# A change to a kernel

A Trainium2 kernel in raw Bass. Each change is traced through the code before it is run; then its result is given, and at the end why.

## The inputs

From the reference program:

~~~python
kernel_name = 'mk_hybrid_d1_jaxref_r8_64bb93'
~~~

The reference program's inputs, by name, type and shape:

~~~text
L0_attn_a_x: float32 [8, 512, 128]
L0_attn_a_Wq: float32 [128, 128]
L0_attn_a_Wk: float32 [128, 128]
L0_attn_a_Wv: float32 [128, 128]
L0_attn_a_Wb: float32 [16, 128]
L0_attn_a_Wo: float32 [128, 128]
L0_attn_a_conv_q: float32 [128, 4]
L0_attn_a_conv_k: float32 [128, 4]
L0_attn_a_conv_v: float32 [128, 4]
L0_attn_a_o_norm_w: float32 [8]
L0_attn_b_Wq: float32 [128, 128]
L0_attn_b_Wk: float32 [128, 128]
L0_attn_b_Wv: float32 [128, 128]
L0_attn_b_Wo: float32 [128, 128]
L0_attn_b_bo: float32 [128]
L0_ffn_Wg: float32 [128, 8]
L0_ffn_W1: float32 [8, 128, 256]
L0_ffn_W2: float32 [8, 256, 128]
~~~

## The kernel

This version passes the check below. Parts that the changes do not touch are left out, as marked.

~~~python
from contextlib import ExitStack
import concourse.bass as bass
from concourse import mybir
F32 = mybir.dt.float32
ALU = mybir.AluOpType
ACT = mybir.ActivationFunctionType
AX_X = mybir.AxisListType.X
B, L, D = 8, 512, 128
H, HD = 16, 8
KC = 4
E, FF = 8, 256
CH = 64
NCH = L // CH
NT = B * CH
J = NT // 128
NB = CH // 2
FC = FF // 128
HV = HD + 1
NP = H // 2
LN_EPS, DELTA_EPS, LIN_EPS = 1e-5, 1e-6, 1e-5
QSCALE = float(HD) ** -0.5
def due(count):
    return not isinstance(count, int) or count > 0
def held(eng, count):
    return count if isinstance(count, int) else eng.snap(eng.to_reg(count))
def bc(ap, axis, n):
    ap = ap.unsqueeze(axis)
    shape = list(ap.shape)
    shape[axis] = n
    return ap.to_broadcast(shape)
def build(nc, d, out):
    with ExitStack() as ctx:
        def sb(name, shape):
            return ctx.enter_context(nc.sbuf_tensor(name, shape, F32))
        def sem(name):
            return ctx.enter_context(nc.semaphore(name))
        ident = sb("ident", [128, 128])
# ... lines 38 to 40 left out
        state_mask = sb("state_mask", [128, H, HV])
        head_mask = sb("head_mask", [128, HD])
        wqkv = sb("wqkv", [128, 3, D])
        conv = sb("conv", [128, 3, KC, D])
        wtap = sb("wtap", [128, 3, KC, D])
        wbeta = sb("wbeta", [128, H])
        wo_a = sb("wo_a", [128, D])
# ... lines 48 to 56 left out
        w2 = sb("w2", [128, E, FC, D])
        eps_ln = sb("eps_ln", [128, 1])
        eps_on = sb("eps_on", [128, 1])
        one_col = sb("one_col", [128, 1])
        x_in = sb("x_in", [128, J, D])
        bn6 = sb("bn6", [128, J, 6])
        mv = sb("mv", [128, J, 2])
# ... lines 64 to 68 left out
        beta_T = sb("beta_T", [H, NT])
        sq = sb("sq", [128, 2, NT])
        rqk = sb("rqk", [128, 2, NT])
        pin = sb("pin", [128, 3, HD, CH])
        beta_p = sb("beta_p", [128, CH])
        q_p = sb("q_p", [128, HD, CH])
        k_p = sb("k_p", [128, HD, CH])
        nkb = sb("nkb", [128, HD, CH])
        prod_mem = sb("prod_mem", [128, CH * HD * HV])
        prod = prod_mem[:].rearrange("p (t m e) -> p t m e", t=CH, m=HD)
        u = sb("u", [128, NB, 2, HD])
        hist_mem = sb("hist_mem", [128, (NB + 1) * HD * HD * 3])
        hist = hist_mem[:].rearrange("p (n m d s) -> p n m d s", n=NB + 1, m=HD, d=HD)
        dots = sb("dots", [128, 2, NB, HD])
        ng = sb("ng", [128, NB])
        nqk = sb("nqk", [128, NB])
        oq_mem = sb("oq_mem", [128, NB * HD * HD])
        oq = oq_mem[:].rearrange("p (n m d) -> p n m d", n=NB, m=HD)
        ofix = sb("ofix", [128, NB, HD])
        o_p = sb("o_p", [128, HD, CH])
        o_T = sb("o_T", [128, NT])
        osq = sb("osq", [128, NT])
# ... lines 91 to 132 left out
        x3 = oq_mem[:, 2 * NT:3 * NT].rearrange("p (j d) -> p j d", j=J)
        bank = ctx.enter_context(nc.psum_tensor("bank", [128, 8, 512], F32))
        TB, QB, KB, MB, XB, ZB, YB = 0, 1, 2, 3, 4, 5, 7
        s_qkv = nc.dram_tensor("s_qkv", [3, B, D, CH], F32, kind="Internal").ap()
        s_beta = nc.dram_tensor("s_beta", [B, H, CH], F32, kind="Internal").ap()
        s_o = nc.dram_tensor("s_o", [B, H, HD, CH], F32, kind="Internal").ap()
        s_x = nc.dram_tensor("s_x", [NCH, 128, J * D], F32, kind="Internal").ap()
        go, w_loaded, taps_ready = sem("go"), sem("w_loaded"), sem("taps_ready")
        pool_ready = sem("pool_ready")
# ... lines 142 to 146 left out
        beta_ready, silu_ready = sem("beta_ready"), sem("silu_ready")
        squared, norms, norm_max = sem("squared"), sem("norms"), sem("norm_max")
        norm_log, norm_ready, qk_ready = sem("norm_log"), sem("norm_ready"), sem("qk_ready")
        qkv_stored, pairs_loaded = sem("qkv_stored"), sem("pairs_loaded")
        pairs_taken, dot_ready = sem("pairs_taken"), sem("dot_ready")
        scal_ready, step, o_part = sem("scal_ready"), sem("step"), sem("o_part")
        o_ready, o_stored, o_loaded = sem("o_ready"), sem("o_stored"), sem("o_loaded")
        o_squared, o_norms, o_log = sem("o_squared"), sem("o_norms"), sem("o_log")
        o_rnorm, on_ready, o_projected = sem("o_rnorm"), sem("on_ready"), sem("o_projected")
        xr_loaded = sem("xr_loaded")
# ... lines 157 to 172 left out
        lin_transposed, linT_ready, lin_projected = sem("lin_transposed"), sem("linT_ready"), sem("lin_projected")
        x3_ready = sem("x3_ready")
        psum_inv = sem("psum_inv")
        WEIGHTS = [(ident, d["ident"]), (wqkv, d["wqkv"]), (conv, d["conv"]), (wbeta, d["wbeta"]),
                   (ones_block, d["ones_block"]), (wo_a, d["wo_a"]), (onorm, d["onorm"]), (wg, d["wg"]),
                   (lower, d["lower"]), (w1, d["w1"]), (w2, d["w2"]), (causal, d["causal"]),
                   (state_mask, d["state_mask"]), (head_mask, d["head_mask"]), (wqk_b, d["wqk_b"]),
                   (wv_b, d["wv_b"]), (wo_b, d["wo_b"]), (bo_row, d["bo_row"])]
        ALL_W = 16 * len(WEIGHTS)
        block = ctx.enter_context(nc.Block())
        @block.sync
        def _(sp):
            def load_x(c):
                taken = held(sp, J * c)
                sp.wait_ge(go, 1)
                if due(taken):
                    sp.wait_ge(xn_ready, taken)
                sp.dma_start(x_in[:].rearrange("p j d -> p (j d)"), d["x"][c]).then_inc(x_loaded, 16)
            def pairs(c):
                one, two, three = held(sp, c + 1), held(sp, 2 * (c + 1)), held(sp, 3 * (c + 1))
                read, stored, taken = held(sp, 16 * 4 * c), held(sp, 16 * 4 * (c + 1)), held(sp, 5 * c)
                sp.wait_ge(go, 1)
                sp.wait_ge(qk_ready, two)
                sp.wait_ge(silu_ready, three)
                sp.wait_ge(beta_ready, one)
                if due(read):
                    sp.wait_ge(pairs_loaded, read)
                for z in range(3):
                    sp.dma_start(s_qkv[z].rearrange("b p t -> p b t"),
                                 qkv[:, z, :].rearrange("p (b t) -> p b t", b=B)).then_inc(qkv_stored, 16)
                sp.dma_start(s_beta.rearrange("b h t -> h b t"),
                             beta_T[:].rearrange("h (b t) -> h b t", b=B)).then_inc(qkv_stored, 16)
                sp.wait_ge(go, 1)
                sp.wait_ge(qkv_stored, stored)
                if due(taken):
                    sp.wait_ge(pairs_taken, taken)
                for z in range(3):
                    sp.dma_start(pin[:, z].rearrange("p d t -> p (d t)"),
                                 s_qkv[z].rearrange("b (h d) t -> (b h) (d t)", h=H)).then_inc(pairs_loaded, 16)
                sp.dma_start(beta_p[:], s_beta.rearrange("b h t -> (b h) t")).then_inc(pairs_loaded, 16)
            def heads_out(c):
                last, this, stored = held(sp, c), held(sp, c + 1), held(sp, 16 * (c + 1))
                sp.wait_ge(go, 1)
                sp.wait_ge(o_ready, this)
                sp.dma_start(s_o.rearrange("b h m t -> (b h) (m t)"),
                             o_p[:].rearrange("p m t -> p (m t)")).then_inc(o_stored, 16)
                sp.wait_ge(go, 1)
                if due(last):
                    sp.wait_ge(x1_ready, last)
                sp.dma_start(x_r[:].rearrange("p j d -> p (j d)"), d["x"][c]).then_inc(xr_loaded, 16)
                sp.wait_ge(go, 1)
                sp.wait_ge(o_stored, stored)
                if due(last):
                    sp.wait_ge(on_ready, last)
                sp.dma_start(o_T[:].rearrange("p (b t) -> p b t", b=B),
                             s_o.rearrange("b h m t -> (h m) b t")).then_inc(o_loaded, 16)
            def store_mid(c):
                this = held(sp, c + 1)
                sp.wait_ge(go, 1)
                sp.wait_ge(x2_ready, this)
                sp.dma_start(s_x[c], x2[:].rearrange("p j d -> p (j d)")).then_inc(x2_stored, 16)
            def load_mid(c):
                last, stored = held(sp, c), held(sp, 16 * (c + 1))
                sp.wait_ge(go, 1)
                sp.wait_ge(x2_stored, stored)
                if due(last):
                    sp.wait_ge(x3_ready, last)
                sp.dma_start(x_b[:].rearrange("p j d -> p (j d)"), s_x[c]).then_inc(xb_loaded, 16)
# ... lines 241 to 246 left out
            for dst, src in WEIGHTS:
                sp.dma_start(dst[:], src).then_inc(w_loaded, 16)
            load_x(1)
            pairs(0)
            load_x(2)
            pairs(1)
            heads_out(0)
            load_x(3)
            pairs(2)
            store_mid(0)
            with sp.Fori(2, NCH - 2) as i:
                heads_out(i - 1)
                load_x(i + 2)
                pairs(i + 1)
                store_mid(i - 1)
            heads_out(NCH - 3)
            pairs(NCH - 1)
            store_mid(NCH - 3)
            heads_out(NCH - 2)
            store_mid(NCH - 2)
            heads_out(NCH - 1)
            store_mid(NCH - 1)
            load_mid(0)
            load_mid(1)
# ... lines 271 to 277 left out
        def _(pool):
            nc.gpsimd.memset(one_col[:], 1.0).then_inc(go, 1)
            nc.gpsimd.memset(xnT[:, :, 0:KC - 1], 0.0).then_inc(pool_ready, 1)
            nc.gpsimd.memset(eps_ln[:], LN_EPS).then_inc(pool_ready, 1)
            nc.gpsimd.memset(eps_on[:], DELTA_EPS).then_inc(pool_ready, 1)
            nc.gpsimd.memset(ones_row[:], 1.0).then_inc(pool_ready, 1)
            nc.gpsimd.memset(state[:].rearrange("p b h e -> p (b h e)"), 0.0).then_inc(pool_ready, 1)
            nc.gpsimd.memset(v_bd[:].rearrange("p b n r e -> p (b n r e)"), 0.0).then_inc(pool_ready, 1)
            pool.wait_ge(pool_ready, 6)
            for par in range(2):
                nc.gpsimd.memset(v_bd[64 * par:64 * par + 64, :, :, par, HD], 1.0).then_inc(pool_ready, 1)
        POOL_ALL = 8
        @block.scalar
        def _(act):
            def prep_rstd(c):
                act.wait_ge(mv_ready, J * (c + 1))
                nc.scalar.activation(rstd[:], mv[:, :, 1], ACT.Ln, bias=eps_ln[:]).then_inc(rstd_log, 1)
                act.wait_ge(rstd_log, c + 1)
                nc.scalar.activation(rstd[:], rstd[:], ACT.Exp, scale=-0.5).then_inc(rstd_ready, 1)
# ... lines 297 to 323 left out
            def prep_square(c):
                act.wait_ge(silu_ready, 3 * c + 2)
                nc.scalar.activation(sq[:], qkv[:, 0:2], ACT.Square).then_inc(squared, 1)
            def prep_norm(c):
                act.wait_ge(norm_max, c + 1)
                nc.scalar.activation(rqk[:], rqk[:], ACT.Ln).then_inc(norm_log, 1)
                act.wait_ge(norm_log, c + 1)
                nc.scalar.activation(rqk[:], rqk[:], ACT.Exp, scale=-0.5).then_inc(norm_ready, 1)
            def out_square(c):
                act.wait_ge(o_loaded, 16 * (c + 1))
                nc.scalar.activation(osq[:], o_T[:], ACT.Square).then_inc(o_squared, 1)
            def out_norm(c):
# ... lines 336 to 374 left out
            def moe_expert(n, e):
                if e + 2 < E:
                    moe_scale(n, e + 2)
                moe_relu(n, e)
                if e + 1 < E:
                    moe_xeT(n, e + 1)
            def moe_end(n):
                act.wait_ge(y_part, E * (n + 1))
                nc.scalar.copy(yT[:], bank[:, YB, :]).then_inc(yT_ready, 1)
            def prep(c, first=False):
                prep_rstd(c)
                prep_xnT(c, first)
                for z in range(3):
                    prep_sigmoid(c, z)
                prep_beta(c)
                prep_square(c)
                prep_norm(c)
            def out_moe(c):
                out_square(c)
                out_norm(c)
                moe_rstd(c)
                moe_xfT(c)
                moe_exp(c)
                moe_start(c)
                for e in range(E):
                    moe_expert(c, e)
                moe_end(c)
            def both(i):
                c, n = i + 1, i - 1
                prep_rstd(c)
                prep_xnT(c)
                out_square(n)
# ... lines 407 to 448 left out
            act.wait_ge(go, 1)
            act.wait_ge(pool_ready, POOL_ALL)
            prep(0, first=True)
            prep(1)
            both(1)
            with act.Fori(2, NCH - 1) as i:
                both(i)
            out_moe(NCH - 2)
            out_moe(NCH - 1)
            def lin_pre(c):
                prep_rstd(NCH + c)
                lin_xT(c)
# ... lines 461 to 501 left out
        def _(pe):
# ... lines 503 to 580 left out
            def moe_expert(n, e):
                moe_up(n, e)
                if e + 1 < E:
                    moe_xe(n, e + 1)
                if e >= 1:
                    moe_down(n, e - 1)
            def moe_end(n):
                moe_down(n, E - 1)
                pe.wait_ge(yT_ready, n + 1)
                for j in range(J):
                    last = nc.tensor.transpose(bank[:, YB, 128 * j:128 * j + 128], yT[:, 128 * j:128 * j + 128], ident[:])
                last.then_inc(y_transposed, 1)
            def prep(c):
                prep_transpose(c)
                for z in range(3):
                    prep_project(c, z)
                prep_beta(c)
                prep_norms(c)
            def out_moe(c):
                out_norms(c)
                out_project(c)
                moe_transpose(c)
                moe_route(c)
                moe_xe(c, 0)
                for e in range(E):
                    moe_expert(c, e)
                moe_end(c)
            def both(i):
                c, n = i + 1, i - 1
                prep_transpose(c)
                out_norms(n)
                prep_project(c, 0)
                out_project(n)
                prep_project(c, 1)
                moe_transpose(n)
                prep_project(c, 2)
                moe_route(n)
                prep_beta(c)
                prep_norms(c)
                moe_xe(n, 0)
                for e in range(E):
                    moe_expert(n, e)
                moe_end(n)
            pe.wait_ge(w_loaded, ALL_W)
            pe.wait_ge(pool_ready, POOL_ALL)
            pe.wait_ge(taps_ready, 2)
            prep(0)
            prep(1)
            both(1)
            with pe.Fori(2, NCH - 1) as i:
                both(i)
            out_moe(NCH - 2)
            out_moe(NCH - 1)
            def lin_project(c):
                pe.wait_ge(xnT_ready, NCH + c + 1)
                if due(3 * c):
# ... lines 637 to 716 left out
            def lin_pre(c):
                prep_transpose(NCH + c)
# ... lines 719 to 775 left out
        def _(dve):
# ... lines 777 to 789 left out
            def prep_stats(c):
                dve.wait_ge(x_loaded, 16 * (c + 1))
                stats(x_in, bn6, mv, bn_done, mv_ready, c)
            def prep_xn(c):
                dve.wait_ge(rstd_ready, c + 1)
                if due(c):
                    dve.wait_ge(xn_transposed, c)
                normed(xn, x_in, mv, rstd, xn_ready)
            def prep_silu(c, z):
                dve.wait_ge(sig_ready, 3 * c + z + 1)
                if z == 0:
                    if due(16 * 4 * c):
                        dve.wait_ge(qkv_stored, 16 * 4 * c)
                tt(qkv[:, z], bank[:, (QB, KB, QB)[z], :], sig[:, z], ALU.mult).then_inc(silu_ready, 1)
            def prep_norm_max(c):
                dve.wait_ge(norms, c + 1)
                ts(rqk[:], bank[:, QB:QB + 2, :], DELTA_EPS ** 2, None, ALU.max).then_inc(norm_max, 1)
            def prep_qk(c):
                dve.wait_ge(norm_ready, c + 1)
                stt(qkv[:, 0], qkv[:, 0], QSCALE, rqk[:, 0], ALU.mult, ALU.mult).then_inc(qk_ready, 1)
                tt(qkv[:, 1], qkv[:, 1], rqk[:, 1], ALU.mult).then_inc(qk_ready, 1)
            def delta_pre(c, first=False):
                dve.wait_ge(pairs_loaded, 16 * 4 * (c + 1))
                nc.vector.tensor_copy(q_p[:], pin[:, 0]).then_inc(pairs_taken, 1)
                nc.vector.tensor_copy(k_p[:], pin[:, 1]).then_inc(pairs_taken, 1)
                stt(nkb[:], pin[:, 1], -1.0, bc(beta_p[:], 1, HD), ALU.mult, ALU.mult).then_inc(pairs_taken, 1)
                tt(prod[:, :, :, HD].rearrange("p t m -> p m t"), pin[:, 2], bc(beta_p[:], 1, HD), ALU.mult
                   ).then_inc(pairs_taken, 1)
                if first:
                    nc.vector.memset(hist[:, 0, :, :, 2], 0.0).then_inc(pairs_taken, 1)
                else:
                    nc.vector.tensor_copy(hist[:, 0, :, :, 2], hist[:, NB, :, :, 2]).then_inc(pairs_taken, 1)
                dve.wait_ge(pairs_taken, 5 * c + 3)
                tt(dots[:, 0], nkb[:, :, 1::2].rearrange("p d n -> p n d"), k_p[:, :, 0::2].rearrange("p d n -> p n d"),
                   ALU.mult).then_inc(dot_ready, 1)
                tt(dots[:, 1], q_p[:, :, 0::2].rearrange("p d n -> p n d"), k_p[:, :, 1::2].rearrange("p d n -> p n d"),
                   ALU.mult).then_inc(dot_ready, 1)
                dve.wait_ge(dot_ready, 2 * c + 1)
                red(ng[:], dots[:, 0], AX_X, ALU.add).then_inc(scal_ready, 1)
                dve.wait_ge(dot_ready, 2 * c + 2)
                red(nqk[:], dots[:, 1], AX_X, ALU.add, negate=True).then_inc(scal_ready, 1)
                dve.wait_ge(pairs_taken, 5 * (c + 1))
                dve.wait_ge(scal_ready, 2 * (c + 1))
            def delta_block(c, n):
                at = 5 * (NB * c + n)
                s_in = hist[:, n, :, :, 2]
                if n:
                    if due(at):
                        dve.wait_ge(step, at)
                t = slice(2 * n, 2 * n + 2)
                tt(prod[:, t, :, 0:HD], bc(s_in, 1, 2), bc(nkb[:, :, t].rearrange("p d t -> p t d"), 2, HD), ALU.mult
                   ).then_inc(step, 1)
                dve.wait_ge(step, at + 1)
                red(u[:, n], prod[:, t], AX_X, ALU.add).then_inc(step, 1)
                dve.wait_ge(step, at + 2)
                stt(u[:, n, 1], u[:, n, 0], ng[:, n:n + 1], u[:, n, 1], ALU.mult, ALU.add).then_inc(step, 1)
                dve.wait_ge(step, at + 3)
                tt(hist[:, n, :, :, 0:2].rearrange("p m d s -> p s m d"), bc(u[:, n], 3, HD),
                   bc(k_p[:, :, t].rearrange("p d t -> p t d"), 2, HD), ALU.mult).then_inc(step, 1)
                dve.wait_ge(step, at + 4)
                red(hist[:, n + 1, :, :, 2], hist[:, n], AX_X, ALU.add).then_inc(step, 1)
            def delta_out(c):
                dve.wait_ge(step, 5 * NB * (c + 1))
                if due(16 * c):
                    dve.wait_ge(o_stored, 16 * c)
                for s in range(2):
                    if s:
                        dve.wait_ge(o_part, 5 * c + 3)
                    tt(oq, hist[:, 1:, :, :, 2], bc(q_p[:, :, s::2].rearrange("p d n -> p n d"), 2, HD), ALU.mult
                       ).then_inc(o_part, 1)
                    if s == 0:
                        tt(ofix[:], u[:, :, 1], bc(nqk[:], 2, HD), ALU.mult).then_inc(o_part, 1)
                    dve.wait_ge(o_part, 5 * c + (1, 4)[s])
                    red(o_p[:, :, s::2].rearrange("p m n -> p n m"), oq, AX_X, ALU.add).then_inc(o_part, 1)
                dve.wait_ge(o_part, 5 * (c + 1))
                o0 = o_p[:, :, 0::2].rearrange("p m n -> p n m")
                tt(o0, o0, ofix[:], ALU.add).then_inc(o_ready, 1)
            def out_on(c):
                dve.wait_ge(o_rnorm, c + 1)
                tt(on[:], o_T[:], orn[:], ALU.mult).then_inc(on_ready, 1)
            def out_residual(c):
                dve.wait_ge(o_projected, c + 1)
                dve.wait_ge(xr_loaded, 16 * (c + 1))
                tt(x1[:], x_r[:], bank[:, MB, :].rearrange("p (j d) -> p j d", j=J), ALU.add).then_inc(x1_ready, 1)
                dve.wait_ge(x1_ready, c + 1)
                stats(x1, bn6f, mvf, bnf_done, mvf_ready, c)
            def moe_xn(n, src):
                dve.wait_ge(rstdf_ready, n + 1)
                if due(E * n):
                    dve.wait_ge(xe_ready, E * n)
                normed(xf, src, mvf, rstdf, xf_ready)
# ... lines 881 to 908 left out
            def moe_residual(n, stored):
                dve.wait_ge(y_transposed, n + 1)
                if due(stored):
                    dve.wait_ge(x2_stored, stored)
                tt(x2[:], x1[:], bank[:, YB, :].rearrange("p (j d) -> p j d", j=J), ALU.add).then_inc(x2_ready, 1)
            dve.wait_ge(w_loaded, ALL_W)
            tt(wtap[:], bc(wqkv[:], 2, KC), conv[:], ALU.mult).then_inc(taps_ready, 1)
            ts(wo_n[:], wo_a[:], onorm[:], None, ALU.mult).then_inc(taps_ready, 1)
            dve.wait_ge(pool_ready, POOL_ALL)
            def prep_all(c):
                prep_stats(c)
                prep_xn(c)
                for z in range(3):
                    prep_silu(c, z)
                prep_norm_max(c)
                prep_qk(c)
            def step1(i, prep=True, moe=True, first=False):
                c, n = i + 1, i - 1
                delta_pre(i, first)
                for blk in range(NB):
                    delta_block(i, blk)
                    if prep:
                        if blk == 0:
                            prep_stats(c)
                        elif blk == 1:
                            prep_xn(c)
                        elif blk in (5, 7, 10):
                            prep_silu(c, (5, 7, 10).index(blk))
                        elif blk == 13:
                            prep_norm_max(c)
                        elif blk == 15:
                            prep_qk(c)
                    if moe:
                        if blk == 4:
                            out_on(n)
                        elif blk == 6:
                            out_residual(n)
                        elif blk == 8:
                            moe_xn(n, x1)
                        elif blk == 11:
                            moe_rank(n)
                        elif blk == 12:
                            moe_gate(n)
                delta_out(i)
                if moe:
                    moe_residual(n, 16 * n)
            prep_all(0)
            step1(0, moe=False, first=True)
            step1(1)
            with dve.Fori(2, NCH - 1) as i:
                step1(i)
            step1(NCH - 1, prep=False)
            n = NCH - 1
            out_on(n)
            out_residual(n)
            moe_xn(n, x1)
            moe_rank(n)
            moe_gate(n)
            moe_residual(n, 16 * n)
            def lin_pre(c):
                dve.wait_ge(xb_loaded, 16 * (c + 1))
                stats(x_b, bn6, mv, bn_done, mv_ready, NCH + c)
# ... lines 971 to 1063 left out
def kernel(**inputs):
# ... lines 1065 to 1075 left out
    arrays = {
# ... lines 1077 to 1081 left out
        "onorm": np.tile(a("attn_a_o_norm_w"), H)[:, None],
# ... lines 1083 to 1098 left out
    d = {k: nc.dram_tensor("in_" + k, v.shape, mybir.dt.from_np(v.dtype), kind="ExternalInput").ap()
         for k, v in arrays.items()}
    out = nc.dram_tensor("out_x", (NCH, 128, J * D), F32, kind="ExternalOutput").ap()
# ... lines 1102 to 1106 left out
~~~

## The check

Each version is built for the chip and then run in the instruction-level simulator with its race detector on. The run must end, and the outputs must be finite and agree with the reference within bounds. A version can fail by a data race, a semaphore race, a deadlock, NaN or inf, wrong values, a read of memory that it has not written, or a refusal by the build. The simulator fills memory that was never written with NaN and refuses most reads of bytes that still belong to an earlier tile.

## Change 1, to the kernel above

~~~diff
--- before.py
+++ after.py
@@ -13,7 +13,10 @@
 NCH = L // CH
 NT = B * CH
 J = NT // 128
-NB = CH // 2
+BS = 4
+NB = CH // BS
+O_GROUPS = ((0, 8), (8, 13), (13, 16))
+PAIRS = BS * (BS - 1) // 2
 FC = FF // 128
 HV = HD + 1
 NP = H // 2
@@ -41,7 +44,6 @@
         state_mask = sb("state_mask", [128, H, HV])
         head_mask = sb("head_mask", [128, HD])
         wqkv = sb("wqkv", [128, 3, D])
-        conv = sb("conv", [128, 3, KC, D])
         wtap = sb("wtap", [128, 3, KC, D])
         wbeta = sb("wbeta", [128, H])
         wo_a = sb("wo_a", [128, D])
@@ -57,6 +59,8 @@
         w2 = sb("w2", [128, E, FC, D])
         eps_ln = sb("eps_ln", [128, 1])
         eps_on = sb("eps_on", [128, 1])
+        eps_l2 = sb("eps_l2", [128, 1])
+        neg_l2 = sb("neg_l2", [128, 1])
         one_col = sb("one_col", [128, 1])
         x_in = sb("x_in", [128, J, D])
         bn6 = sb("bn6", [128, J, 6])
@@ -69,22 +73,22 @@
         beta_T = sb("beta_T", [H, NT])
         sq = sb("sq", [128, 2, NT])
         rqk = sb("rqk", [128, 2, NT])
-        pin = sb("pin", [128, 3, HD, CH])
+        pin = sb("pin", [128, 2, HD, CH])
         beta_p = sb("beta_p", [128, CH])
         q_p = sb("q_p", [128, HD, CH])
         k_p = sb("k_p", [128, HD, CH])
-        nkb = sb("nkb", [128, HD, CH])
+        wv = sb("wv", [128, 2 * HD, CH])
+        kk = sb("kk", [128, HD, PAIRS, NB])
+        wv_part = sb("wv_part", [128, 2 * HD, BS - 1, NB])
+        nw = sb("nw", [128, HD, CH])
         prod_mem = sb("prod_mem", [128, CH * HD * HV])
         prod = prod_mem[:].rearrange("p (t m e) -> p t m e", t=CH, m=HD)
-        u = sb("u", [128, NB, 2, HD])
-        hist_mem = sb("hist_mem", [128, (NB + 1) * HD * HD * 3])
+        u = sb("u", [128, NB, BS, HD])
+        hist_mem = sb("hist_mem", [128, (NB + 1) * HD * HD * (BS + 1)])
         hist = hist_mem[:].rearrange("p (n m d s) -> p n m d s", n=NB + 1, m=HD, d=HD)
-        dots = sb("dots", [128, 2, NB, HD])
-        ng = sb("ng", [128, NB])
-        nqk = sb("nqk", [128, NB])
-        oq_mem = sb("oq_mem", [128, NB * HD * HD])
-        oq = oq_mem[:].rearrange("p (n m d) -> p n m d", n=NB, m=HD)
-        ofix = sb("ofix", [128, NB, HD])
+        qk = sb("qk", [128, HD, BS, NB])
+        oq_mem = sb("oq_mem", [128, 8 * BS * HD * HD])
+        ofix = sb("ofix", [128, BS, NB, HD])
         o_p = sb("o_p", [128, HD, CH])
         o_T = sb("o_T", [128, NT])
         osq = sb("osq", [128, NT])
@@ -133,8 +137,8 @@
         x3 = oq_mem[:, 2 * NT:3 * NT].rearrange("p (j d) -> p j d", j=J)
         bank = ctx.enter_context(nc.psum_tensor("bank", [128, 8, 512], F32))
         TB, QB, KB, MB, XB, ZB, YB = 0, 1, 2, 3, 4, 5, 7
-        s_qkv = nc.dram_tensor("s_qkv", [3, B, D, CH], F32, kind="Internal").ap()
-        s_beta = nc.dram_tensor("s_beta", [B, H, CH], F32, kind="Internal").ap()
+        s_qkv = nc.dram_tensor("s_qkv", [NCH, 3, B, D, CH], F32, kind="Internal").ap()
+        s_beta = nc.dram_tensor("s_beta", [NCH, B, H, CH], F32, kind="Internal").ap()
         s_o = nc.dram_tensor("s_o", [B, H, HD, CH], F32, kind="Internal").ap()
         s_x = nc.dram_tensor("s_x", [NCH, 128, J * D], F32, kind="Internal").ap()
         go, w_loaded, taps_ready = sem("go"), sem("w_loaded"), sem("taps_ready")
@@ -147,10 +151,9 @@
         beta_ready, silu_ready = sem("beta_ready"), sem("silu_ready")
         squared, norms, norm_max = sem("squared"), sem("norms"), sem("norm_max")
         norm_log, norm_ready, qk_ready = sem("norm_log"), sem("norm_ready"), sem("qk_ready")
-        qkv_stored, pairs_loaded = sem("qkv_stored"), sem("pairs_loaded")
-        pairs_taken, dot_ready = sem("pairs_taken"), sem("dot_ready")
-        scal_ready, step, o_part = sem("scal_ready"), sem("step"), sem("o_part")
-        o_ready, o_stored, o_loaded = sem("o_ready"), sem("o_stored"), sem("o_loaded")
+        qkv_stored, kv_loaded, q_loaded = sem("qkv_stored"), sem("kv_loaded"), sem("q_loaded")
+        pre, taken, step, o_part = sem("pre"), sem("taken"), sem("step"), sem("o_part")
+        o_stored, o_loaded = sem("o_stored"), sem("o_loaded")
         o_squared, o_norms, o_log = sem("o_squared"), sem("o_norms"), sem("o_log")
         o_rnorm, on_ready, o_projected = sem("o_rnorm"), sem("on_ready"), sem("o_projected")
         xr_loaded = sem("xr_loaded")
@@ -173,12 +176,17 @@
         lin_transposed, linT_ready, lin_projected = sem("lin_transposed"), sem("linT_ready"), sem("lin_projected")
         x3_ready = sem("x3_ready")
         psum_inv = sem("psum_inv")
-        WEIGHTS = [(ident, d["ident"]), (wqkv, d["wqkv"]), (conv, d["conv"]), (wbeta, d["wbeta"]),
+        WEIGHTS = [(ident, d["ident"]), (wqkv, d["wqkv"]), (wtap, d["conv"]), (wbeta, d["wbeta"]),
                    (ones_block, d["ones_block"]), (wo_a, d["wo_a"]), (onorm, d["onorm"]), (wg, d["wg"]),
                    (lower, d["lower"]), (w1, d["w1"]), (w2, d["w2"]), (causal, d["causal"]),
                    (state_mask, d["state_mask"]), (head_mask, d["head_mask"]), (wqk_b, d["wqk_b"]),
                    (wv_b, d["wv_b"]), (wo_b, d["wo_b"]), (bo_row, d["bo_row"])]
         ALL_W = 16 * len(WEIGHTS)
+        POOL_ALL = 10
+        TAKES = 4
+        FIRST = [i * (BS - 1) - i * (i - 1) // 2 for i in range(BS)]
+        PRE_OPS = 2 + (BS - 1) + 3 + 2 * (BS - 1)
+        OUT_OPS = 3 + 3 + 13 * len(O_GROUPS)
         block = ctx.enter_context(nc.Block())
         @block.sync
         def _(sp):
@@ -188,32 +196,39 @@
                 if due(taken):
                     sp.wait_ge(xn_ready, taken)
                 sp.dma_start(x_in[:].rearrange("p j d -> p (j d)"), d["x"][c]).then_inc(x_loaded, 16)
-            def pairs(c):
+            def pairs_out(c):
                 one, two, three = held(sp, c + 1), held(sp, 2 * (c + 1)), held(sp, 3 * (c + 1))
-                read, stored, taken = held(sp, 16 * 4 * c), held(sp, 16 * 4 * (c + 1)), held(sp, 5 * c)
                 sp.wait_ge(go, 1)
                 sp.wait_ge(qk_ready, two)
                 sp.wait_ge(silu_ready, three)
                 sp.wait_ge(beta_ready, one)
-                if due(read):
-                    sp.wait_ge(pairs_loaded, read)
                 for z in range(3):
-                    sp.dma_start(s_qkv[z].rearrange("b p t -> p b t"),
+                    sp.dma_start(s_qkv[c, z].rearrange("b p t -> p b t"),
                                  qkv[:, z, :].rearrange("p (b t) -> p b t", b=B)).then_inc(qkv_stored, 16)
-                sp.dma_start(s_beta.rearrange("b h t -> h b t"),
+                sp.dma_start(s_beta[c].rearrange("b h t -> h b t"),
                              beta_T[:].rearrange("h (b t) -> h b t", b=B)).then_inc(qkv_stored, 16)
+            def pairs_in(c):
+                stored, last = held(sp, 16 * 4 * (c + 1)), held(sp, TAKES * c)
                 sp.wait_ge(go, 1)
                 sp.wait_ge(qkv_stored, stored)
-                if due(taken):
-                    sp.wait_ge(pairs_taken, taken)
-                for z in range(3):
+                if due(last):
+                    sp.wait_ge(taken, last)
+                for z in range(2):
                     sp.dma_start(pin[:, z].rearrange("p d t -> p (d t)"),
-                                 s_qkv[z].rearrange("b (h d) t -> (b h) (d t)", h=H)).then_inc(pairs_loaded, 16)
-                sp.dma_start(beta_p[:], s_beta.rearrange("b h t -> (b h) t")).then_inc(pairs_loaded, 16)
+                                 s_qkv[c, z + 1].rearrange("b (h d) t -> (b h) (d t)", h=H)).then_inc(kv_loaded, 16)
+                sp.dma_start(beta_p[:], s_beta[c].rearrange("b h t -> (b h) t")).then_inc(kv_loaded, 16)
+            def q_in(c):
+                last, stored = held(sp, OUT_OPS * c), held(sp, 16 * 4 * (c + 1))
+                sp.wait_ge(go, 1)
+                sp.wait_ge(qkv_stored, stored)
+                if due(last):
+                    sp.wait_ge(o_part, last)
+                sp.dma_start(q_p[:].rearrange("p d t -> p (d t)"),
+                             s_qkv[c, 0].rearrange("b (h d) t -> (b h) (d t)", h=H)).then_inc(q_loaded, 16)
             def heads_out(c):
-                last, this, stored = held(sp, c), held(sp, c + 1), held(sp, 16 * (c + 1))
+                last, this, stored = held(sp, c), held(sp, OUT_OPS * (c + 1)), held(sp, 16 * (c + 1))
                 sp.wait_ge(go, 1)
-                sp.wait_ge(o_ready, this)
+                sp.wait_ge(o_part, this)
                 sp.dma_start(s_o.rearrange("b h m t -> (b h) (m t)"),
                              o_p[:].rearrange("p m t -> p (m t)")).then_inc(o_stored, 16)
                 sp.wait_ge(go, 1)
@@ -247,24 +262,40 @@
             for dst, src in WEIGHTS:
                 sp.dma_start(dst[:], src).then_inc(w_loaded, 16)
             load_x(1)
-            pairs(0)
+            pairs_out(0)
+            pairs_in(0)
             load_x(2)
-            pairs(1)
+            pairs_out(1)
+            pairs_in(1)
+            q_in(0)
+            load_x(3)
+            pairs_out(2)
+            pairs_in(2)
             heads_out(0)
-            load_x(3)
-            pairs(2)
-            store_mid(0)
-            with sp.Fori(2, NCH - 2) as i:
+            q_in(1)
+            load_x(4)
+            pairs_out(3)
+            with sp.Fori(2, NCH - 3) as i:
+                pairs_in(i + 1)
                 heads_out(i - 1)
-                load_x(i + 2)
-                pairs(i + 1)
-                store_mid(i - 1)
+                q_in(i)
+                load_x(i + 3)
+                store_mid(i - 2)
+                pairs_out(i + 2)
+            pairs_in(NCH - 2)
+            heads_out(NCH - 4)
+            q_in(NCH - 3)
+            store_mid(NCH - 5)
+            pairs_out(NCH - 1)
+            pairs_in(NCH - 1)
             heads_out(NCH - 3)
-            pairs(NCH - 1)
+            q_in(NCH - 2)
+            store_mid(NCH - 4)
+            heads_out(NCH - 2)
+            q_in(NCH - 1)
             store_mid(NCH - 3)
-            heads_out(NCH - 2)
+            heads_out(NCH - 1)
             store_mid(NCH - 2)
-            heads_out(NCH - 1)
             store_mid(NCH - 1)
             load_mid(0)
             load_mid(1)
@@ -280,13 +311,96 @@
             nc.gpsimd.memset(xnT[:, :, 0:KC - 1], 0.0).then_inc(pool_ready, 1)
             nc.gpsimd.memset(eps_ln[:], LN_EPS).then_inc(pool_ready, 1)
             nc.gpsimd.memset(eps_on[:], DELTA_EPS).then_inc(pool_ready, 1)
+            nc.gpsimd.memset(eps_l2[:], DELTA_EPS ** 2).then_inc(pool_ready, 1)
+            nc.gpsimd.memset(neg_l2[:], -DELTA_EPS ** 2).then_inc(pool_ready, 1)
             nc.gpsimd.memset(ones_row[:], 1.0).then_inc(pool_ready, 1)
             nc.gpsimd.memset(state[:].rearrange("p b h e -> p (b h e)"), 0.0).then_inc(pool_ready, 1)
             nc.gpsimd.memset(v_bd[:].rearrange("p b n r e -> p (b n r e)"), 0.0).then_inc(pool_ready, 1)
-            pool.wait_ge(pool_ready, 6)
+            pool.wait_ge(pool_ready, 8)
             for par in range(2):
                 nc.gpsimd.memset(v_bd[64 * par:64 * par + 64, :, :, par, HD], 1.0).then_inc(pool_ready, 1)
-        POOL_ALL = 8
+            tt = nc.gpsimd.tensor_tensor
+            def delta_pre(c):
+                base = PRE_OPS * c
+                keys, values = wv[:, 0:HD], wv[:, HD:2 * HD]
+                by_step = wv[:].rearrange("p f (n j) -> p f j n", j=BS)
+                k_step = pin[:, 0].rearrange("p d (n j) -> p d j n", j=BS)
+                pool.wait_ge(kv_loaded, 16 * 3 * (c + 1))
+                if due(c):
+                    pool.wait_ge(taken, TAKES * c)
+                tt(keys, pin[:, 0], bc(beta_p[:], 1, HD), ALU.mult).then_inc(pre, 1)
+                tt(values, pin[:, 1], bc(beta_p[:], 1, HD), ALU.mult).then_inc(pre, 1)
+                pool.wait_ge(pre, base + 1)
+                for i in range(BS - 1):
+                    tt(kk[:, :, FIRST[i]:FIRST[i + 1]], by_step[:, 0:HD, i + 1:], bc(k_step[:, :, i], 2, BS - 1 - i), ALU.mult
+                       ).then_inc(pre, 1)
+                for k in range(3):
+                    pool.wait_ge(pre, base + 2 + BS - 1 + k)
+                    half = HD >> (k + 1)
+                    tt(kk[:, 0:half], kk[:, 0:half], kk[:, half:2 * half], ALU.add).then_inc(pre, 1)
+                for i in range(BS - 1):
+                    part = wv_part[:, :, 0:BS - 1 - i]
+                    pool.wait_ge(pre, base + 2 + BS + 2 + 2 * i)
+                    tt(part, bc(by_step[:, :, i], 2, BS - 1 - i), bc(kk[:, 0, FIRST[i]:FIRST[i + 1]], 1, 2 * HD), ALU.mult
+                       ).then_inc(pre, 1)
+                    pool.wait_ge(pre, base + 2 + BS + 3 + 2 * i)
+                    tt(by_step[:, :, i + 1:], by_step[:, :, i + 1:], part, ALU.subtract).then_inc(pre, 1)
+            def delta_out(c):
+                base = OUT_OPS * c
+                q_step = q_p[:].rearrange("p d (n j) -> p d j n", j=BS)
+                k_step = k_p[:].rearrange("p d (n j) -> p d j n", j=BS)
+                o_step = o_p[:].rearrange("p m (n j) -> p m n j", j=BS)
+                pool.wait_ge(q_loaded, 16 * (c + 1))
+                pool.wait_ge(taken, TAKES * (c + 1))
+                tt(qk[:, :, 0], q_step[:, :, 0], k_step[:, :, 0], ALU.mult).then_inc(o_part, 1)
+                tt(qk[:, :, 1:3], bc(q_step[:, :, 1], 2, 2), k_step[:, :, 2:4], ALU.mult).then_inc(o_part, 1)
+                tt(qk[:, :, 3], q_step[:, :, 2], k_step[:, :, 3], ALU.mult).then_inc(o_part, 1)
+                for k in range(3):
+                    pool.wait_ge(o_part, base + 3 + k)
+                    half = HD >> (k + 1)
+                    tt(qk[:, 0:half], qk[:, 0:half], qk[:, half:2 * half], ALU.add).then_inc(o_part, 1)
+                if due(c):
+                    pool.wait_ge(o_stored, 16 * c)
+                for g, (first, end) in enumerate(O_GROUPS):
+                    at, n = base + 6 + 13 * g, slice(first, end)
+                    oq = oq_mem[:, 0:(end - first) * BS * HD * HD].rearrange("p (n j m d) -> p n j m d", j=BS, m=HD, d=HD)
+                    flat = oq_mem[:, 0:(end - first) * BS * HD * HD].rearrange("p (x d) -> p x d", d=HD)
+                    pool.wait_ge(step, BS * (NB * c + end))
+                    if g:
+                        pool.wait_ge(o_part, at - 6)
+                    for j in range(BS):
+                        s_at = hist[:, first + (j > 0):end + (j > 0), :, :, BS]
+                        tt(oq[:, :, j], s_at, bc(q_step[:, :, j, n].rearrange("p d n -> p n d"), 2, HD), ALU.mult
+                           ).then_inc(o_part, 1)
+                    fix = ofix[:, :, n]
+                    tt(fix[:, 0], u[:, n, 0], bc(qk[:, 0, 0, n], 2, HD), ALU.mult).then_inc(o_part, 1)
+                    tt(fix[:, 1:3], u[:, n, 2:4].rearrange("p n j m -> p j n m"), bc(qk[:, 0, 1:3, n], 3, HD), ALU.mult
+                       ).then_inc(o_part, 1)
+                    tt(fix[:, 3], u[:, n, 3], bc(qk[:, 0, 3, n], 2, HD), ALU.mult).then_inc(o_part, 1)
+                    pool.wait_ge(o_part, at + 4)
+                    tt(flat[:, :, 0:4], flat[:, :, 0:4], flat[:, :, 4:8], ALU.add).then_inc(o_part, 1)
+                    pool.wait_ge(o_part, at + 8)
+                    tt(flat[:, :, 0:2], flat[:, :, 0:2], flat[:, :, 2:4], ALU.add).then_inc(o_part, 1)
+                    pool.wait_ge(o_part, at + 9)
+                    tt(o_p[:, :, BS * first:BS * end].rearrange("p m t -> p t m"),
+                       flat[:, :, 0].rearrange("p (t m) -> p t m", m=HD), flat[:, :, 1].rearrange("p (t m) -> p t m", m=HD),
+                       ALU.add).then_inc(o_part, 1)
+                    pool.wait_ge(o_part, at + 10)
+                    tt(o_step[:, :, n, 0], o_step[:, :, n, 0], fix[:, 0].rearrange("p n m -> p m n"), ALU.add
+                       ).then_inc(o_part, 1)
+                    tt(o_step[:, :, n, 1:3].rearrange("p m n j -> p j m n"),
+                       o_step[:, :, n, 1:3].rearrange("p m n j -> p j m n"), fix[:, 1::2].rearrange("p j n m -> p j m n"),
+                       ALU.subtract).then_inc(o_part, 1)
+                    pool.wait_ge(o_part, at + 12)
+                    last = tt(o_step[:, :, n, 1], o_step[:, :, n, 1], fix[:, 2].rearrange("p n m -> p m n"), ALU.subtract)
+                    last.then_inc(o_part, 1)
+            delta_pre(0)
+            delta_pre(1)
+            delta_out(0)
+            with pool.Fori(1, NCH - 1) as i:
+                delta_pre(i + 1)
+                delta_out(i)
+            delta_out(NCH - 1)
         @block.scalar
         def _(act):
             def prep_rstd(c):
@@ -325,8 +439,10 @@
                 act.wait_ge(silu_ready, 3 * c + 2)
                 nc.scalar.activation(sq[:], qkv[:, 0:2], ACT.Square).then_inc(squared, 1)
             def prep_norm(c):
+                act.wait_ge(norms, c + 1)
+                nc.scalar.activation(rqk[:], bank[:, QB:QB + 2, :], ACT.Relu, bias=neg_l2[:]).then_inc(norm_max, 1)
                 act.wait_ge(norm_max, c + 1)
-                nc.scalar.activation(rqk[:], rqk[:], ACT.Ln).then_inc(norm_log, 1)
+                nc.scalar.activation(rqk[:], rqk[:], ACT.Ln, bias=eps_l2[:]).then_inc(norm_log, 1)
                 act.wait_ge(norm_log, c + 1)
                 nc.scalar.activation(rqk[:], rqk[:], ACT.Exp, scale=-0.5).then_inc(norm_ready, 1)
             def out_square(c):
@@ -400,7 +516,7 @@
                     moe_expert(c, e)
                 moe_end(c)
             def both(i):
-                c, n = i + 1, i - 1
+                c, n = i + 2, i - 1
                 prep_rstd(c)
                 prep_xnT(c)
                 out_square(n)
@@ -450,11 +566,12 @@
             act.wait_ge(pool_ready, POOL_ALL)
             prep(0, first=True)
             prep(1)
+            prep(2)
             both(1)
-            with act.Fori(2, NCH - 1) as i:
+            with act.Fori(2, NCH - 2) as i:
                 both(i)
-            out_moe(NCH - 2)
-            out_moe(NCH - 1)
+            for c in range(NCH - 3, NCH):
+                out_moe(c)
             def lin_pre(c):
                 prep_rstd(NCH + c)
                 lin_xT(c)
@@ -606,7 +723,7 @@
                     moe_expert(c, e)
                 moe_end(c)
             def both(i):
-                c, n = i + 1, i - 1
+                c, n = i + 2, i - 1
                 prep_transpose(c)
                 out_norms(n)
                 prep_project(c, 0)
@@ -626,11 +743,12 @@
             pe.wait_ge(taps_ready, 2)
             prep(0)
             prep(1)
+            prep(2)
             both(1)
-            with pe.Fori(2, NCH - 1) as i:
+            with pe.Fori(2, NCH - 2) as i:
                 both(i)
-            out_moe(NCH - 2)
-            out_moe(NCH - 1)
+            for c in range(NCH - 3, NCH):
+                out_moe(c)
             def lin_project(c):
                 pe.wait_ge(xnT_ready, NCH + c + 1)
                 if due(3 * c):
@@ -801,69 +919,39 @@
                     if due(16 * 4 * c):
                         dve.wait_ge(qkv_stored, 16 * 4 * c)
                 tt(qkv[:, z], bank[:, (QB, KB, QB)[z], :], sig[:, z], ALU.mult).then_inc(silu_ready, 1)
-            def prep_norm_max(c):
-                dve.wait_ge(norms, c + 1)
-                ts(rqk[:], bank[:, QB:QB + 2, :], DELTA_EPS ** 2, None, ALU.max).then_inc(norm_max, 1)
             def prep_qk(c):
                 dve.wait_ge(norm_ready, c + 1)
                 stt(qkv[:, 0], qkv[:, 0], QSCALE, rqk[:, 0], ALU.mult, ALU.mult).then_inc(qk_ready, 1)
                 tt(qkv[:, 1], qkv[:, 1], rqk[:, 1], ALU.mult).then_inc(qk_ready, 1)
-            def delta_pre(c, first=False):
-                dve.wait_ge(pairs_loaded, 16 * 4 * (c + 1))
-                nc.vector.tensor_copy(q_p[:], pin[:, 0]).then_inc(pairs_taken, 1)
-                nc.vector.tensor_copy(k_p[:], pin[:, 1]).then_inc(pairs_taken, 1)
-                stt(nkb[:], pin[:, 1], -1.0, bc(beta_p[:], 1, HD), ALU.mult, ALU.mult).then_inc(pairs_taken, 1)
-                tt(prod[:, :, :, HD].rearrange("p t m -> p m t"), pin[:, 2], bc(beta_p[:], 1, HD), ALU.mult
-                   ).then_inc(pairs_taken, 1)
+            def delta_take(c, first=False):
+                dve.wait_ge(pre, PRE_OPS * (c + 1))
+                nc.vector.tensor_copy(prod[:, :, :, HD].rearrange("p t m -> p m t"), wv[:, HD:2 * HD]).then_inc(taken, 1)
+                ts(nw[:], wv[:, 0:HD], -1.0, None, ALU.mult).then_inc(taken, 1)
                 if first:
-                    nc.vector.memset(hist[:, 0, :, :, 2], 0.0).then_inc(pairs_taken, 1)
+                    nc.vector.memset(hist[:, 0, :, :, BS], 0.0).then_inc(taken, 1)
                 else:
-                    nc.vector.tensor_copy(hist[:, 0, :, :, 2], hist[:, NB, :, :, 2]).then_inc(pairs_taken, 1)
-                dve.wait_ge(pairs_taken, 5 * c + 3)
-                tt(dots[:, 0], nkb[:, :, 1::2].rearrange("p d n -> p n d"), k_p[:, :, 0::2].rearrange("p d n -> p n d"),
-                   ALU.mult).then_inc(dot_ready, 1)
-                tt(dots[:, 1], q_p[:, :, 0::2].rearrange("p d n -> p n d"), k_p[:, :, 1::2].rearrange("p d n -> p n d"),
-                   ALU.mult).then_inc(dot_ready, 1)
-                dve.wait_ge(dot_ready, 2 * c + 1)
-                red(ng[:], dots[:, 0], AX_X, ALU.add).then_inc(scal_ready, 1)
-                dve.wait_ge(dot_ready, 2 * c + 2)
-                red(nqk[:], dots[:, 1], AX_X, ALU.add, negate=True).then_inc(scal_ready, 1)
-                dve.wait_ge(pairs_taken, 5 * (c + 1))
-                dve.wait_ge(scal_ready, 2 * (c + 1))
-            def delta_block(c, n):
-                at = 5 * (NB * c + n)
-                s_in = hist[:, n, :, :, 2]
+                    dve.wait_ge(o_part, OUT_OPS * (c - 1) + 6 + 13)
+                    nc.vector.tensor_copy(hist[:, 0, :, :, BS], hist[:, NB, :, :, BS]).then_inc(taken, 1)
+                nc.vector.tensor_copy(k_p[:], pin[:, 0]).then_inc(taken, 1)
+                dve.wait_ge(taken, TAKES * (c + 1))
+            def delta_block(c, n, first=False):
+                at = 4 * (NB * c + n)
+                s_in = hist[:, n, :, :, BS]
+                t = slice(BS * n, BS * n + BS)
+                for g, (begin, _) in enumerate(O_GROUPS):
+                    if g and n == begin - 1 and not first:
+                        dve.wait_ge(o_part, OUT_OPS * (c - 1) + 6 + 13 * (g + 1))
                 if n:
-                    if due(at):
-                        dve.wait_ge(step, at)
-                t = slice(2 * n, 2 * n + 2)
-                tt(prod[:, t, :, 0:HD], bc(s_in, 1, 2), bc(nkb[:, :, t].rearrange("p d t -> p t d"), 2, HD), ALU.mult
+                    dve.wait_ge(step, at)
+                tt(prod[:, t, :, 0:HD], bc(s_in, 1, BS), bc(nw[:, :, t].rearrange("p d t -> p t d"), 2, HD), ALU.mult
                    ).then_inc(step, 1)
                 dve.wait_ge(step, at + 1)
                 red(u[:, n], prod[:, t], AX_X, ALU.add).then_inc(step, 1)
                 dve.wait_ge(step, at + 2)
-                stt(u[:, n, 1], u[:, n, 0], ng[:, n:n + 1], u[:, n, 1], ALU.mult, ALU.add).then_inc(step, 1)
+                tt(hist[:, n, :, :, 0:BS].rearrange("p m d s -> p s m d"), bc(u[:, n], 3, HD),
+                   bc(k_p[:, :, t].rearrange("p d t -> p t d"), 2, HD), ALU.mult).then_inc(step, 1)
                 dve.wait_ge(step, at + 3)
-                tt(hist[:, n, :, :, 0:2].rearrange("p m d s -> p s m d"), bc(u[:, n], 3, HD),
-                   bc(k_p[:, :, t].rearrange("p d t -> p t d"), 2, HD), ALU.mult).then_inc(step, 1)
-                dve.wait_ge(step, at + 4)
-                red(hist[:, n + 1, :, :, 2], hist[:, n], AX_X, ALU.add).then_inc(step, 1)
-            def delta_out(c):
-                dve.wait_ge(step, 5 * NB * (c + 1))
-                if due(16 * c):
-                    dve.wait_ge(o_stored, 16 * c)
-                for s in range(2):
-                    if s:
-                        dve.wait_ge(o_part, 5 * c + 3)
-                    tt(oq, hist[:, 1:, :, :, 2], bc(q_p[:, :, s::2].rearrange("p d n -> p n d"), 2, HD), ALU.mult
-                       ).then_inc(o_part, 1)
-                    if s == 0:
-                        tt(ofix[:], u[:, :, 1], bc(nqk[:], 2, HD), ALU.mult).then_inc(o_part, 1)
-                    dve.wait_ge(o_part, 5 * c + (1, 4)[s])
-                    red(o_p[:, :, s::2].rearrange("p m n -> p n m"), oq, AX_X, ALU.add).then_inc(o_part, 1)
-                dve.wait_ge(o_part, 5 * (c + 1))
-                o0 = o_p[:, :, 0::2].rearrange("p m n -> p n m")
-                tt(o0, o0, ofix[:], ALU.add).then_inc(o_ready, 1)
+                red(hist[:, n + 1, :, :, BS], hist[:, n], AX_X, ALU.add).then_inc(step, 1)
             def out_on(c):
                 dve.wait_ge(o_rnorm, c + 1)
                 tt(on[:], o_T[:], orn[:], ALU.mult).then_inc(on_ready, 1)
@@ -912,7 +1000,7 @@
                     dve.wait_ge(x2_stored, stored)
                 tt(x2[:], x1[:], bank[:, YB, :].rearrange("p (j d) -> p j d", j=J), ALU.add).then_inc(x2_ready, 1)
             dve.wait_ge(w_loaded, ALL_W)
-            tt(wtap[:], bc(wqkv[:], 2, KC), conv[:], ALU.mult).then_inc(taps_ready, 1)
+            tt(wtap[:], bc(wqkv[:], 2, KC), wtap[:], ALU.mult).then_inc(taps_ready, 1)
             ts(wo_n[:], wo_a[:], onorm[:], None, ALU.mult).then_inc(taps_ready, 1)
             dve.wait_ge(pool_ready, POOL_ALL)
             def prep_all(c):
@@ -920,45 +1008,44 @@
                 prep_xn(c)
                 for z in range(3):
                     prep_silu(c, z)
-                prep_norm_max(c)
                 prep_qk(c)
-            def step1(i, prep=True, moe=True, first=False):
-                c, n = i + 1, i - 1
-                delta_pre(i, first)
+            def step1(i, prep=True, moe=True, residual=True, first=False):
+                c, n = i + 2, i - 1
+                delta_take(i, first)
                 for blk in range(NB):
-                    delta_block(i, blk)
+                    delta_block(i, blk, first)
                     if prep:
                         if blk == 0:
                             prep_stats(c)
                         elif blk == 1:
                             prep_xn(c)
-                        elif blk in (5, 7, 10):
-                            prep_silu(c, (5, 7, 10).index(blk))
-                        elif blk == 13:
-                            prep_norm_max(c)
-                        elif blk == 15:
+                        elif blk in (6, 8, 10):
+                            prep_silu(c, (6, 8, 10).index(blk))
+                        elif blk == 14:
                             prep_qk(c)
+                    if residual and blk == 3:
+                        moe_residual(n - 1, 16 * (n - 1))
                     if moe:
-                        if blk == 4:
+                        if blk == 5:
                             out_on(n)
-                        elif blk == 6:
+                        elif blk == 7:
                             out_residual(n)
-                        elif blk == 8:
+                        elif blk == 9:
                             moe_xn(n, x1)
                         elif blk == 11:
                             moe_rank(n)
                         elif blk == 12:
                             moe_gate(n)
-                delta_out(i)
-                if moe:
-                    moe_residual(n, 16 * n)
             prep_all(0)
-            step1(0, moe=False, first=True)
-            step1(1)
-            with dve.Fori(2, NCH - 1) as i:
+            prep_all(1)
+            step1(0, moe=False, residual=False, first=True)
+            step1(1, residual=False)
+            with dve.Fori(2, NCH - 2) as i:
                 step1(i)
+            step1(NCH - 2, prep=False)
             step1(NCH - 1, prep=False)
             n = NCH - 1
+            moe_residual(n - 1, 16 * (n - 1))
             out_on(n)
             out_residual(n)
             moe_xn(n, x1)
~~~

### Trace

1. The hunks in diff order.
 - Constants: `BS = 4`, `NB` becomes 16, `O_GROUPS`, `PAIRS = 6`.
 - SBUF: `conv`, `nkb`, `dots`, `ng`, `nqk` go. `eps_l2`, `neg_l2`, `wv`, `kk`, `wv_part`, `nw`, `qk` arrive. `pin`, `u`, `hist_mem`, `oq_mem`, `ofix` are reshaped.
 - DRAM: `s_qkv` and `s_beta` gain a chunk axis.
 - Semaphores: `kv_loaded`, `q_loaded`, `pre`, `taken`; `o_ready` goes and `o_part` replaces it.
 - `WEIGHTS` loads `conv` into `wtap`. `POOL_ALL = 10`.
 - Sync: `pairs` splits into `pairs_out`, `pairs_in`, `q_in`, with a new order.
 - GpSimd: new `delta_pre` and `delta_out`.
 - Scalar: Relu writes `rqk`. Scalar and PE run two chunks ahead.
 - Vector: `delta_take`, four-step `delta_block`, and `moe_residual` one step later.

2. Space. Removed: `conv` 6144 B, one plane of `pin` 2048 B, `dots` 2048 B, and `hist_mem` falls from 6336 to 5440 floats (3584 B). Added: `wv` 4096 B, `kk` 3072 B, `wv_part` 3072 B, `qk` 2048 B, `ofix` 1024 B, and small columns. The total does not grow. `oq_mem` stays at 2048 floats, so the `x3` slice still fits.

3. Start-up counts. Before its wait the GpSimd block increments `pool_ready` for xnT, eps_ln, eps_on, eps_l2, neg_l2, ones_row, state and v_bd: 8. Two more give 10 = `POOL_ALL`. The in-place `wtap` product runs after `wait_ge(w_loaded, ALL_W)`, so its bytes have landed.

4. `delta_pre` counts. `PRE_OPS` = 2+3+3+6 = 14. For c=0: keys 1, values 2, three `kk` products 3 to 5. The tree waits 5, 6, 7 and ends at 8. i=0 waits 8, makes 9, waits 9, makes 10; i=2 ends at 14. `FIRST` = 0, 3, 5, 6, so the slices hold 3, 2 and 1 pairs. Does the substitution read finished rows? Row i is final once the subtract of pass i-1 is waited for, so it does. The Skill's warning about Q7 cores and consecutive Pool instructions concerns partitions owned by other cores; these operands stay on their own partitions and dependent steps have waits.

5. Reuse of `pin`, `wv`, `k_p`. `pairs_in(c)` waits `taken` 4c. Vector reaches those takes only after `pre` 14c, so GpSimd has finished with `pin`. `delta_pre(c)` waits the same count before overwriting `wv`. For c=1 Vector waits `o_part` 19 before `k_p` is overwritten, beyond the `qk` products at 1 to 3.

6. `hist` and `u` against GpSimd. Group 0 reads states 0 to 8, group 1 states 8 to 13, group 2 states 13 to 16. In chunk c, `delta_take` waits 45(c-1)+19, block 7 waits +32 before writing state 8, and block 12 waits +45 before state 13. `OUT_OPS` = 6+39 = 45. GpSimd waits `step` 4(16c+end), and each block makes four increments. Both directions are closed.

7. Is the loose `wait_ge(o_part, at - 6)` harmful? At g=1 it asks only for base+13. GpSimd has already waited for base+16 and base+18 in group 0, however, and the reads of `oq_mem` end at base+16. It is redundant, not a race.

8. The first write of `rqk` in a chunk is now Scalar's. For chunk c, Scalar waits `norms` c+1, which needs `squared`, which needs `silu_ready` 3c+2. Vector issues that silu after `prep_qk(c-1)`, and the Trainium skill gives VectorE's queue as strict FIFO, so the old reads precede it. Relu(x-1e-12)+1e-12 equals the former maximum apart from rounding. The waits inside `prep_norms` and `prep_project` are left out.

9. Progress on Sync. `pairs_in(1)` needs `taken` 4, `load_x(3)` needs `xn_ready` 12 from step 0 block 1, and `pairs_out(2)` needs block 14. `pairs_in(2)` needs the take of step 1, which needs `o_part` 19, fed by `q_in(0)`, already issued. In the loop, i=2: `pairs_in(3)` needs take 2, `q_in(1)` is already issued, and `store_mid(0)` needs the residual at block 3 of step 2. At the tail, `pairs_out(7)` needs step 5, `pairs_in(7)` the take of step 6, and `heads_out(7)` needs `x1_ready` 7 from step 7. No cycle shows.

10. Output algebra. Steps 1, 2 and 3 use the state after the block. Step 1 must lose u2(q1·k2) and u3(q1·k3), and step 2 must lose u3(q2·k3). `fix` planes 1, 2 and 3 hold exactly these, so taking planes 1 and 3 from outputs 1 and 2, then plane 2 from output 1, has the right plan.

11. Shapes of that subtraction. `ofix` is [128, BS, NB, HD], so `fix[:, 1::2]` is p, j, n, m. The destination and first input are `o_step[:, :, n, 1:3].rearrange("p m n j -> p j m n")`. The second input is `fix[:, 1::2].rearrange("p j n m -> p j n m")`, which changes nothing. Does any other rearrangement restore m before n? The neighbours do so with `"p n m -> p m n"`, but this line does not.

12. By group. Group 0 has n=8: the destination is [128,2,8,8] and the input [128,2,8,8]. The shapes agree but m and n are exchanged, so output (m, n) loses the correction of (n, m). Group 1 has n=5: the destination is [128,2,8,5] and the input [128,2,5,8]. Group 2 has [128,2,8,3] against [128,2,3,8]. These operands disagree in shape in a three-operand elementwise instruction. The element counts agree, 80 and 48, so a builder that compares only counts would accept them and the numbers would be wrong. The Trainium skill does not say which comparison the builder makes. Everywhere else the code brings all operands to one shape, as with `flat[:, :, 0].rearrange("p (t m) -> p t m", m=HD)`.

13. Dimensions and engines. The new GpSimd operands have at most three free dimensions and lie in SBUF; the PSUM read is Scalar's.

14. Weighing. Synchronisation closes at every printed place. The transposed correction is certain on every schedule, and no pass can follow from it. Its first meeting is while the kernel is being built, at group 1, where [2,8,5] meets [2,5,8]. The forecast is a refusal on operand shapes; should the shapes go unchecked, wrong values follow.

Verdict before the run: the build refuses it (chance of passing: 4 in 100).

### Result

The version failed with a data race.

~~~text
RaceCondition: Single-core race (core 0)
READ(qk) without proper synchronization with prior op WRITE(qk) which is Pool instruction #50, but this READ is only synchronized with Pool instructions through #49.
Prior Instruction I-499 :  PL TensorTensor wait:S[o_part]>=5 out=[dt.float32@qk_set:[[512, 128], [1, 64]]] in=[dt.float32@qk_set:[[512, 128], [1, 64]], dt.float32@qk_set+64:[[512, 128], [1, 64]]] op=AluOpType.add  update:S[o_part]++1
Current Instruction I-505 :  PL TensorTensor out=[dt.float32@ofix_set:[[512, 128], [1, 64]]] in=[dt.float32@u_set:[[512, 128], [32, 8], [1, 8]], dt.float32@qk_set:[[512, 128], [1, 8], [0, 8]]] op=AluOpType.mult  update:S[o_part]++1
~~~

## Trying a fix

The READ of `qk` (I-505) is the product into `fix[:, 0]`. The prior WRITE (I-499) is the last pass of the `qk` tree, k=2, which waits for `base + 5` and itself brings `o_part` to base+6. Group 0 skips `wait_ge(o_part, at - 6)`, waits only on `step` and issues four state products before the fix product. No wait asks for base+6 until `at + 4`, so program order alone separates the two. The new `delta_out` set this off. One wait for `base + 6` after the tree covers all fix products. The same slip stands in `delta_take`: the copy reads `hist[:, NB]`, last written by block 15 at `step` 64c, while its wait, o_part 45(c-1)+19, vouches only for blocks 0 to 7. The removed `delta_out` on Vector had that wait; it needs `step` 64c.

~~~diff
--- before.py
+++ after.py
@@ -360,4 +360,5 @@
                     half = HD >> (k + 1)
                     tt(qk[:, 0:half], qk[:, 0:half], qk[:, half:2 * half], ALU.add).then_inc(o_part, 1)
+                pool.wait_ge(o_part, base + 6)
                 if due(c):
                     pool.wait_ge(o_stored, 16 * c)
@@ -931,4 +932,5 @@
                     nc.vector.memset(hist[:, 0, :, :, BS], 0.0).then_inc(taken, 1)
                 else:
+                    dve.wait_ge(step, 4 * NB * c)
                     dve.wait_ge(o_part, OUT_OPS * (c - 1) + 6 + 13)
                     nc.vector.tensor_copy(hist[:, 0, :, :, BS], hist[:, NB, :, :, BS]).then_inc(taken, 1)
~~~

The three products and three tree passes give exactly base+6, so the first wait is reachable and closes the reported read. Vector has issued all 64c `step` increments before it takes chunk c, so the second wait cannot deadlock. No count or space changes. The remaining risks are the operand order of the `fix[:, 1::2]` subtraction that steps 11 and 12 question, which the build accepted, and hazards resting on left-out lines, such as buffers reused in the second layer. Chance of passing: 66 in 100.

The patched version passed the check.

The run confirms that the reported pair is ordered; it was not run on a chip. The patch gives the read the wait that the check found missing. The wait for `base + 6` also holds back four state products that read no `qk`; just before `tt(fix[:, 0]` would serve too. The `step` hunk was not tested alone, so its need is not proven.

## Why change 1 failed

The rule is the check's: a read needs a wait or an explicit drain, the wait its own engine's or one carried to it through another engine's waits, that covers the write it depends on, on the same engine too (TensorE apart). Before the change the scalar sums were ordered by Vector's `dve.wait_ge(scal_ready, 2 * (c + 1))`, which went with the old `delta_pre`.

On the chip, both instructions cover 128 partitions, so each Q7 core reads its own partitions. The Trainium skill's GPSIMD page starts a core's next instruction after its share of the last, and puts the hazard on partitions of a different core. This pair is objected to by the checker only.

The same rule holds for Vector's copy out of `hist[:, NB]`. Block 15's own waits cover `step` only to its third operation, and the increment of its `red` had no wait before the copy. That this would be reported is likely, not run.

The trace in hindsight. No step visited the pair. Step 7 examined `at - 6` for g=1 and skipped g=0, where no `o_part` wait exists. Step 4's method, applied to `pool.wait_ge(o_part, base + 3 + k)`, gives a last wait of `base + 5` and a last increment of `base + 6`.

Step 6, "Both directions are closed", checked Vector against GpSimd and left out Vector's own read of `hist[:, NB]`. The earlier code had waited `5 * NB * (c + 1)` in Vector's `delta_out`; the patched version restores such a wait. Step 14's "Synchronisation closes at every printed place" is therefore false.

Steps 11 and 12 were also false about the second input of the subtraction. The printed second input is `fix[:, 1::2].rearrange("p j n m -> p j m n")`, misread in step 11. Its shapes are [2,8,8], [2,8,5] and [2,8,3], matching the destination. Step 14's "The transposed correction is certain on every schedule", its "no pass can follow from it" and its forecast of a refusal rest on that misreading and are false too. The build got through, and the patched version passed with the line unchanged.

To carry over. For each write that a later operation reads, on the same engine too, compare the count of its increment with the waits that stand before the first reader, directly or through another engine, including the first loop trip that a condition exempts. The last pass of a reduction tree is one such write. For each removed block, list the waits it also gave to later operations on its own engine.
